# A change to a kernel

A Trainium2 kernel in raw Bass. Each change is traced through the code before it is run; then its result is given, and at the end why.

## The inputs

From the reference program:

~~~python
kernel_name = 'mk_gnn_resnorm_d2_gnn_r8_6564ee'
_drawn_inputs = setup_inputs
def setup_inputs(seed: int=0):
    np.random.seed(seed)
    _w = jnp.asarray
    def _rec_inputs():
        import jax
        import jax.numpy as jnp
        _gk = jax.random.key(seed)
        x = -0.000202 + 1 * jax.random.normal(jax.random.fold_in(_gk, 1), (12500, 256), jnp.float32)
        src = jax.random.randint(jax.random.fold_in(_gk, 2), (200000,), 0, 12500, jnp.int32)
        dst = jax.random.randint(jax.random.fold_in(_gk, 3), (200000,), 0, 12500, jnp.int32)
        _o = jnp.argsort(dst, stable=True)
        src = src[_o]
        dst = dst[_o]
        return (x, src, dst)
    x, src, dst = _rec_inputs()
    def _L0_gnn_setup():
        import jax, jax.numpy as jnp
        import numpy as np
        N_NODES = 3125
        N_EDGES = 50000
        D = 256
        key = jax.random.key(seed)
        k1, k2, k3, k4, k5 = jax.random.split(key, 5)
        feat = jax.random.normal(k1, (N_NODES, D), dtype=jnp.float32)
        src = jax.random.randint(k2, (N_EDGES,), 0, N_NODES, dtype=jnp.int32)
        dst = jax.random.randint(k3, (N_EDGES,), 0, N_NODES, dtype=jnp.int32)
        a = float(np.sqrt(6.0 / (D + D)))
        W1 = jax.random.uniform(k4, (D, D), minval=-a, maxval=a, dtype=jnp.float32)
        W2 = jax.random.uniform(k5, (D, D), minval=-a, maxval=a, dtype=jnp.float32)
        b = jnp.zeros((D,), dtype=jnp.float32)
        return {'feat': feat, 'W1': W1, 'W2': W2, 'b': b, 'src': src, 'dst': dst}
    _L0_gnn_all = _L0_gnn_setup()
    _L0_gnn_in = {k: v for k, v in _L0_gnn_all.items() if k in ('W1', 'W2', 'b')}
    del _L0_gnn_all
    def _L1_gnn_setup():
        import jax, jax.numpy as jnp
        import numpy as np
        N_NODES = 12500
        N_EDGES = 200000
        IN_DIM = 256
        OUT_DIM = 256
        key = jax.random.key(seed)
        k1, k2, k3 = jax.random.split(key, 3)
        x = jax.random.normal(k1, (N_NODES, IN_DIM), dtype=jnp.float32)
        limit = 0.1 * np.sqrt(6.0 / (IN_DIM + OUT_DIM))
        W = jax.random.uniform(k2, (OUT_DIM, IN_DIM), dtype=jnp.float32, minval=-limit, maxval=limit)
        b = jnp.zeros((OUT_DIM,), dtype=jnp.float32)
        edge_index = jax.random.randint(k3, (2, N_EDGES), 0, N_NODES, dtype=jnp.int64)
        return {'x': x, 'W': W, 'b': b, 'edge_index': edge_index}
    _L1_gnn_all = _L1_gnn_setup()
    _L1_gnn_in = {k: v for k, v in _L1_gnn_all.items() if k in ('W', 'b')}
    del _L1_gnn_all
    return {'x': x, 'src': src, 'dst': dst, 'L0_gnn_W1': _L0_gnn_in['W1'], 'L0_gnn_W2': _L0_gnn_in['W2'], 'L0_gnn_b': _L0_gnn_in['b'], 'L1_gnn_W': _L1_gnn_in['W'], 'L1_gnn_b': _L1_gnn_in['b']}
def setup_inputs(seed=0):
    import zlib
    import numpy as np
    out = dict(_drawn_inputs(seed))
    spreads = {'L0_gnn_b': (0.0, 0.8), 'L1_gnn_b': (0.0, 0.1)}
    factors = {'L0_gnn_W2': 3.893}
    for name, (base, spread) in spreads.items():
        noise = np.random.default_rng([zlib.crc32(name.encode()), seed]).standard_normal(out[name].shape)
        drawn = base * np.exp(spread * noise) if base else spread * noise
        out[name] = jnp.asarray(drawn.astype(out[name].dtype))
    for name, factor in factors.items():
        out[name] = (out[name] * factor).astype(out[name].dtype)
    return out
~~~

## The kernel

This version passes the check below. Parts that the changes do not touch are left out, as marked.

~~~python
import concourse.bass as bass
from concourse import mybir
from contextlib import ExitStack
F32, BF16, I32 = mybir.dt.float32, mybir.dt.bfloat16, mybir.dt.int32
ALU = mybir.AluOpType
ACT = mybir.ActivationFunctionType
AX = mybir.AxisListType
P = 128
D = 256
KF = D // P
NODES = 12500
EDGES = 200000
NW = -(-NODES // P)
NPAD = NW * P
LAST_ROWS = NODES - (NW - 1) * P
ROUNDS = NW // 2
U = 32
TILES = ROUNDS * U
GT = 8
GR = U // GT
GROUPS = TILES // GT
DW = D + 1
PITCH = 264
ACC_W = NW + 1
BLOCKS = -(-TILES // P)
# ... lines 26 to 31 left out
PAIR = 2
SB = 4
STEP_BATCHES = 72
STEP_TILES = STEP_BATCHES * SB
SRC_BATCHES = (TILES - STEP_TILES) // HB
SPANS = 8
# ... lines 38 to 53 stand in the diff
HAND_PAIRS = (ROUNDS - 2) // 2
# ... lines 55 to 61 stand in the diff
        def sb(name, shape, dt=F32):
            return ctx.enter_context(nc.sbuf_tensor(name, shape, dt))
        def sem(name):
            return ctx.enter_context(nc.semaphore(name))
        big = sb("big", [P, ACC_W * DW])
        acc = big[:, :].rearrange("p (w f) -> p w f", w=ACC_W)
        x_all = big[:, 0:NW * D].rearrange("p (w f) -> p w f", w=NW)
        ring = sb("ring", [P, U, PITCH])
        ring_flat = ring[:, :, :].rearrange("p u f -> p (u f)")
        nat = [ring_flat[:, n * BLOCKS * P:(n + 1) * BLOCKS * P] for n in range(2)]
        nat_i = [ring_flat[:, (2 + n) * BLOCKS * P:(3 + n) * BLOCKS * P].bitcast(I32) for n in range(2)]
        src_col = sb("src_col", [P, TILES + U], I32)
        dst_col = sb("dst_col", [P, TILES])
        dst_rel = sb("dst_rel", [P, TILES + AHEAD * GT])
# ... lines 76 to 82 stand in the diff
            "p (h a n c) -> p h a n c", h=2, a=HB // PAIR, c=PAIR)
        dst_hot = hot_space
        digit_t = hot_space[:, :, :, :].rearrange("p b t n -> p (b t n)")[:, 0:TILES].bitcast(I32)
# ... lines 86 to 91 left out
        idx = sb("idx", [P, U], I32)
        ident = sb("ident", [P, P])
# ... lines 94 to 98 left out
        lane = sb("lane", [P, 1])
# ... lines 100 to 106 left out
        gmin_i = sb("gmin_i", [BLOCKS, GPB], I32)
        bad = sb("bad", [BLOCKS, 4])
        flag = sb("flag", [1, 1], I32)
        base_row = sb("base_row", [1, BLOCKS * GPB], I32)
        block_row = sb("block_row", [1, BLOCKS * GPB], I32)
# ... lines 112 to 118 stand in the diff
        w2_s = sb("w2_s", [P, KF, D])
        wt_s = sb("wt_s", [P, KF, D])
        b0_s = sb("b0_s", [P, D])
        b1_s = sb("b1_s", [P, D])
        x_t = [sb(f"x_t{n}", [P, D]) for n in range(2)]
# ... lines 124 to 133 stand in the diff
        mv = sb("mv", [P, 2, 2])
        banks = ctx.enter_context(nc.psum_tensor("banks", [P, 8, 512], F32))
        def group_sum(buf):
            return banks[:, buf, 0:DW]
        hist = banks[:, 4, 0:HI]
# ... lines 139 to 144 stand in the diff
        edges_padded = sem("edges_padded")
        weights_loaded = sem("weights_loaded")
        x_loaded = sem("x_loaded")
# ... lines 148 to 156 left out
        bases_made = sem("bases_made")
        bases_stored = sem("bases_stored")
        bases_loaded = sem("bases_loaded")
# ... lines 160 to 168 left out
        steps_used = sem("steps_used")
        step_diffs_made = sem("step_diffs_made")
        counts_whole = sem("counts_whole")
# ... lines 172 to 182 stand in the diff
        acc_zeroed_act = sem("acc_zeroed_act")
        acc_zeroed = sem("acc_zeroed")
        idx_ready = sem("idx_ready")
        rows_in = [sem(f"rows_in{u}") for u in range(U)]
# ... lines 187 to 191 left out
        dst_hot_made = sem("dst_hot_made")
        groups_done = sem("groups_done")
        groups_added = sem("groups_added")
        act_turn = sem("act_turn")
# ... lines 196 to 221 left out
        def group_no(layer, i, k):
            return layer * GROUPS + i * GR + k
# ... lines 224 to 226 left out
        def _(sp):
            for s in range(2):
                sp.sem_inc(stored[s], 16)
            sp.wait_ge(edges_padded, 1)
            for n, edges in enumerate((src, dst)):
                whole = (BLOCKS - 1) * P
                v = nat_i[n].rearrange("p (b e) -> p b e", b=BLOCKS)
                sp.dma_start(v[:, 0:BLOCKS - 1, :],
                             edges[0:whole * P].rearrange("(b p e) -> p b e", p=P, e=P)).then_inc(edges_loaded[n], 16)
                sp.dma_start(v[0:FULL_TILES - whole, BLOCKS - 1, :],
                             edges[whole * P:FULL_TILES * P].rearrange("(p e) -> p e", e=P)).then_inc(edges_loaded[n], 16)
# ... lines 238 to 262 stand in the diff
                    sp.dma_start(x_t[s][:, :], rows).then_inc(x_in[s], 16)
                elif isinstance(w, int) and w == NW - 1:
                    sp.dma_start(x_t[s][0:LAST_ROWS, :], x[w * P:NODES, :]).then_inc(x_in[s], 16)
                else:
                    sp.dma_start(x_t[s][:, :], x[bass.ds(w * P, P), :]).then_inc(x_in[s], 16)
            def store(layer, m, w, s):
                sp.wait_ge(out_ready[s], node_no(layer, m) + 1)
                if layer == 0:
                    sp.dma_start(table[1][bass.ds(w * P, P), :], out_t[s][:, :]).then_inc(stored[s], 16)
                elif isinstance(w, int) and w == NW - 1:
                    sp.dma_start(out[w * P:NODES, :], out_t[s][0:LAST_ROWS, :]).then_inc(stored[s], 16)
# ... lines 274 to 281 left out
            def layer_end(layer):
                for s in range(2):
                    sp.wait_ge(stored[s], 16 * ((layer + 1) * ROUNDS + 1))
                if layer == 0:
                    sp.sem_inc(table1_whole, 1)
            def sum_rows(layer, s, w):
                sp.dma_start(sums_t[:, s, :], sums_dram[layer][bass.ds(w * P, P), :]).then_inc(sums_in, 16)
            hand_regs = [sp.alloc_register(f"hand_row{k}") for k in range(HAND_REGS)]
            def hand_no(layer, j):
                return layer * HAND_PAIRS + j
            def load_hand_idx(layer, j):
# ... lines 293 to 303 stand in the diff
                        sp.dma_start(hand[first + k:first + k + 1, :],
                                     table[layer][bass.ds(row, 1), :]).then_inc(hand_rows_in, 16)
            def hand_to_ring(layer, j):
                sp.wait_ge(hand_rows_in, 16 * P * (hand_no(layer, j) + 1))
                sp.wait_ge(groups_done, group_no(layer, 2 * j + 1, GR - 1) + 1)
                sp.dma_start(ring[:, HAND_U, 0:D], hand[:, :]).then_inc(hand_in_ring, 16)
# ... lines 310 to 317 left out
            sp.wait_ge(flag_made, 1)
            disordered = sp.value_load(flag[0:1, 0:1], min_val=0, max_val=1)
# ... lines 320 to 326 stand in the diff
                    gather_by_hand(layer, 0, 0)
                    gather_by_hand(layer, 0, 1)
                    load_hand_idx(layer, 1)
                    with sp.Fori(0, HAND_PAIRS - 2) as j:
                        hand_pair(layer, j)
                    next_pair(layer, 2 * HAND_PAIRS - 4)
                    hand_to_ring(layer, HAND_PAIRS - 2)
                    sp.wait_ge(hand_in_ring, 16 * (hand_no(layer, HAND_PAIRS - 2) + 1))
                    gather_by_hand(layer, HAND_PAIRS - 1, 0)
                    next_pair(layer, 2 * HAND_PAIRS - 3)
# ... lines 337 to 342 stand in the diff
                        store(layer, ROUNDS - 1, NW - 2 + s, s)
                    layer_end(layer)
            with sp.Else():
                sp.wait_ge(acc_zeroed, 1)
                for n in range(2):
                    sp.dma_start(sums_dram[n][0:NPAD, :].rearrange("(p w) f -> p (w f)", p=P),
                                 big[:, 0:NW * DW]).then_inc(sums_zeroed, 16)
                    sp.dma_start(sums_dram[n][NPAD:NPAD + P, :], zeros[:, :]).then_inc(sums_zeroed, 16)
# ... lines 351 to 367 left out
        def _(g):
# ... lines 369 to 387 left out
            nc.gpsimd.affine_select(out=ident[:, :], in_=ident[:, :], compare_op=ALU.not_equal, fill=1.0, base=0,
                                    pattern=[[-1, P]], channel_multiplier=1).then_inc(consts_made, 1)
            nc.gpsimd.affine_select(out=lower[:, :], in_=lower[:, :], compare_op=ALU.is_gt, fill=0.0, base=0,
                                    pattern=[[-1, P]], channel_multiplier=1).then_inc(consts_made, 1)
            for n, (value, offset) in enumerate(((0.25, 0), (-0.25, 1), (0.25, 1 - P))):
# ... lines 393 to 417 stand in the diff
            disordered = g.value_load(flag[0:1, 0:1], min_val=0, max_val=1)
            with g.If(disordered == 0):
# ... lines 420 to 441 stand in the diff
                        g.wait_ge(table1_whole, 1)
                    with g.Fori(0, TILES) as t:
                        g.wait_ge(one_idx_ready, layer * TILES + t + 1)
                        g.sem_inc(gather_turn, 1)
                        g.indirect_dma_start(ring[:, 0, 0:D], None, table[layer],
                                             bass.IndirectOffsetOnAxis(ap=idx[:, 0:1], axis=0)).then_inc(row_in, 16)
                        g.wait_ge(comb_ready, layer * TILES + t + 1)
                        g.sem_inc(gather_turn, 1)
                        g.indirect_dma_start(sums_dram[layer],
                                             bass.IndirectOffsetOnAxis(ap=idx[:, 1:2], axis=0), ring[:, 1, 0:DW], None,
                                             compute_op=ALU.add).then_inc(row_added, 16)
# ... lines 453 to 455 left out
        def _(act):
# ... lines 457 to 463 left out
            nc.scalar.copy(idx[:, :], src_col[:, 0:U]).then_inc(idx_ready, 4)
            def step_batch(n, third):
                act.wait_ge(steps_used, n + 1)
                act.sem_inc(act_turn, 1)
                for t in range(SB):
                    for digit, (first, size) in enumerate(((0, P), (P, HI))):
                        last = nc.scalar.activation(steps[:, third, t, first:first + size], columns[:, 0:size], ACT.Sign,
                                                    bias=step_digits[:, digit, bass.ds(n * SB + t, 1)], scale=-1.0)
                last.then_inc(steps_made, 1)
            act.wait_ge(step_digits_made, 1)
            with act.Fori(0, STEP_BATCHES // 3) as b:
                for third in range(3):
# ... lines 476 to 488 stand in the diff
                if c % 2 == 1:
                    act.wait_ge(table_stored[c], 16)
                    whole = big[:, first * D:end * D].rearrange("p (w f) -> p w f", f=D)
                    last = nc.scalar.copy(whole, zeros[:, 0:D].unsqueeze(1).to_broadcast([P, end - first, D]))
            last.then_inc(acc_zeroed_act, 1)
            def refill(layer, i, q):
                act.wait_ge(groups_done, group_no(layer, i, q) + 1)
                act.sem_inc(act_turn, 1)
                nc.scalar.copy(idx[:, q * QT:(q + 1) * QT],
                               src_col[:, bass.ds(i * U + U + q * QT, QT)]).then_inc(idx_ready, 1)
# ... lines 499 to 506 left out
            def take_turned(layer, m):
                parts = 2 if layer == 0 else 1
                for s in range(2):
# ... lines 510 to 512 left out
                    act.sem_inc(act_turn, 1)
                    nc.scalar.copy(a_t[s][:, 0:parts, :, :].rearrange("p h k n -> p (h k n)"),
                                   turned[s][:, 0:parts * D]).then_inc(a_ready[s], 1)
            def roots(layer, m):
                if layer == 0:
                    act.wait_ge(square_ready, m + 1)
# ... lines 519 to 525 stand in the diff
                            clear_sums(i - 1)
                        else:
                            act.wait_ge(groups_added, group_no(layer, i, LAST_K + 1) + SUMS)
                            take_sums(i - 1, acc[:, bass.ds(2 * i - 2, 2), :])
                        take_turned(layer, i - 1)
                    refill(layer, i, q)
                    if finish and q == LAST_K + 1:
                        roots(layer, i - 1)
            act.wait_ge(flag_made, 1)
            disordered = act.value_load(flag[0:1, 0:1], min_val=0, max_val=1)
            with act.If(disordered == 0):
                for c in range(len(X_CHUNKS)):
                    act.wait_ge(table_stored[c], 16)
                for layer in range(2):
# ... lines 540 to 547 stand in the diff
                        act.wait_ge(groups_added, 2 * GROUPS + SUMS)
                        take_sums(ROUNDS - 1, acc[:, NW - 2:NW, :])
                    take_turned(layer, ROUNDS - 1)
                    roots(layer, ROUNDS - 1)
            with act.Else():
                for layer in range(2):
                    with act.Fori(0, TILES) as t:
                        act.wait_ge(tile_over, layer * TILES + t + 1)
                        act.sem_inc(act_turn, 1)
                        nc.scalar.copy(idx[:, 0:1], src_col[:, bass.ds(t, 1)]).then_inc(one_idx_ready, 1)
# ... lines 558 to 564 left out
        def _(v):
            def ordered():
                v.drain()
            def hot_batch(n, batch, half):
                v.wait_ge(hot_used, n + 1)
                for digit, hots, size in ((src_lo, lo_hot, P), (src_hi, hi_hot, HI)):
                    vals = digit[:, bass.ds(batch * HB, HB)].rearrange("p (a c) -> p a c", c=PAIR)
                    shape = [P, HB // PAIR, size, PAIR]
                    last = nc.vector.tensor_tensor(hots[half], vals.unsqueeze(2).to_broadcast(shape),
# ... lines 574 to 596 left out
            for n, digit in enumerate((src_lo, src_hi)):
                last = nc.vector.tensor_scalar(step_digits[:, n, :], digit[:, TILES - STEP_TILES:TILES], 0.5, None,
# ... lines 599 to 607 left out
            for n, to in enumerate((gmin, gmax)):
                from_tiles = banks[0:BLOCKS, n, 0:P].rearrange("b (j t) -> b j t", t=GT)
                last = nc.vector.tensor_reduce(to[:, :], from_tiles, AX.X, (ALU.min, ALU.max)[n])
            last.then_inc(bounds_read, 1)
            ordered()
            nc.vector.tensor_copy(gmin_i[:, :], gmin[:, :]).then_inc(bases_made, 1)
# ... lines 614 to 617 left out
            nc.vector.tensor_tensor(step_rows[1][:, 0:1], step_sums[:, 0:1], step_rows[0][:, HI - 1:HI],
                                    ALU.add).then_inc(step_diffs_made, 1)
            v.wait_ge(counts_whole, 1)
            nc.vector.tensor_scalar(r[:, :], hist, 1.0, None, ALU.max).then_inc(degree_ready, 1)
# ... lines 622 to 628 stand in the diff
                ordered()
                v.wait_ge(x_scaled_act, c + 1)
                v.sem_inc(x_scaled, 1)
# ... lines 632 to 660 left out
            nc.vector.tensor_copy(dst_rel[:, TILES:TILES + AHEAD * GT], dst_rel[:, 0:AHEAD * GT])
            nc.vector.memset(ring[:, :, D:DW], 1.0).then_inc(ring_ones, 1)
            v.wait_ge(bases_spread, 1)
            for n, keep in enumerate((ALU.is_le, ALU.is_gt)):
# ... lines 665 to 695 stand in the diff
                two = bass.ds(2 * m, 2)
                nc.vector.scalar_tensor_tensor(pair[0], sums[:, :, D], 0.0, r[:, two], ALU.is_gt, ALU.mult)
                for s in range(2):
# ... lines 699 to 701 left out
                    nc.vector.tensor_tensor(halves[:, s, 1, :], x_t[s][:, :], sums[:, s, 0:D],
                                            ALU.mult).then_inc(mixed, 1)
# ... lines 704 to 739 left out
            def moments(layer, m):
# ... lines 741 to 756 left out
                v.sem_inc(var_ready, 1)
            def norm(layer, m):
                v.wait_ge(var_rooted, node_no(layer, m) + 1)
                nc.vector.reciprocal(pair[3], pair[3])
                ordered()
                for s in range(2):
# ... lines 763 to 774 stand in the diff
                    ordered()
                    if finish and k >= LAST_K:
                        done = acc[:, bass.ds(2 * i - 2, 2), :]
                        if k == LAST_K and layer == 0:
                            mix(i - 1, done)
                        if k == LAST_K + 1:
                            finish_sums(layer, i - 1, done)
                            moments(layer, i - 1)
                        if k == LAST_K + 2:
                            norm(layer, i - 1)
            v.wait_ge(w_copied, 1)
            v.wait_ge(weights_loaded, 96)
            v.wait_ge(flag_made, 1)
            disordered = v.value_load(flag[0:1, 0:1], min_val=0, max_val=1)
            with v.If(disordered == 0):
                v.wait_ge(acc_zeroed_act, 1)
                ordered()
# ... lines 792 to 799 stand in the diff
                    finish_sums(layer, ROUNDS - 1, acc[:, NW - 2:NW, :])
                    moments(layer, ROUNDS - 1)
                    norm(layer, ROUNDS - 1)
            with v.Else():
                v.wait_ge(acc_zeroed_act, 1)
                ordered()
                v.sem_inc(acc_zeroed, 1)
                for layer in range(2):
                    with v.Fori(0, TILES) as t:
                        n = layer * TILES + t
                        v.wait_ge(tile_over, n + 1)
                        nc.vector.tensor_copy(scal[:, 5:6], dst_col[:, bass.ds(t, 1)]).then_inc(dcol_ready, 1)
# ... lines 812 to 838 left out
        def _(pe):
# ... lines 840 to 843 left out
            def turn_edges(n):
                pe.wait_ge(edges_float, n + 1)
                for b in range(BLOCKS):
                    rows = P if b < BLOCKS - 1 else LAST_BLOCK_TILES
                    last = nc.tensor.transpose(banks[:, 4 * n + b // 4, (b % 4) * P:(b % 4) * P + rows],
                                               nat[n][0:rows, b * P:(b + 1) * P], ident[0:rows, 0:rows])
                last.then_inc(edges_turned, 1)
            def hist_batch(n, half, first, last_one):
                pe.wait_ge(hot_made, n + 1)
                for t in range(HB):
                    last = nc.tensor.matmul(hist, lo_hot[half][:, t // PAIR, :, t % PAIR],
# ... lines 855 to 857 left out
            def step_batch(n, third, first, last_one):
                pe.wait_ge(steps_made, n + 1)
                for t in range(SB):
                    last = nc.tensor.matmul(step_sums, steps[:, third, t, 0:P], steps[:, third, t, P:P + HI],
# ... lines 862 to 867 left out
            for n in range(2):
                last = nc.tensor.transpose(banks[0:BLOCKS, n, 0:P], bounds[:, n, :], ident[:, :])
# ... lines 870 to 879 left out
            with pe.Fori(1, SPANS - 1) as n:
                span(n, False, False)
            span(SPANS - 1, False, True)
# ... lines 883 to 896 stand in the diff
            pe.wait_ge(bases_float, 1)
            nc.tensor.matmul(banks[:, 7, P:P + GROUPS], ones[0:1, :], base_row_f[:, 0:GROUPS],
                             start=True, stop=True).then_inc(bases_spread, 1)
            def turn_halves(layer, m):
                for s in range(2):
# ... lines 902 to 905 left out
                    for h in range(2 if layer == 0 else 1):
                        for k in range(KF):
                            place = (h * KF + k) * P
                            last = nc.tensor.transpose(turned[s][:, place:place + P], halves[:, s, h, k * P:(k + 1) * P],
                                                       ident[:, :])
                    last.then_inc(halves_turned, 1)
            def products(layer, m):
                weights = (w1_s, w2_s) if layer == 0 else (wt_s,)
                for s in range(2):
                    pe.wait_ge(a_ready[s], node_no(layer, m) + 1)
                    parts = [(a_t[s][:, h, k, :], w[:, k, :]) for h, w in enumerate(weights) for k in range(KF)]
                    for n, (left, right) in enumerate(parts):
                        last = nc.tensor.matmul(project[s], left, right, start=n == 0, stop=n == len(parts) - 1)
# ... lines 919 to 931 stand in the diff
                            pe.wait_ge(rows_in[u], 16 * (rounds_before + 1))
# ... lines 933 to 943 stand in the diff
                            products(layer, i - 1)
            pe.wait_ge(r_made, 1)
            pe.wait_ge(w_copied, 1)
            pe.wait_ge(ring_ones, 1)
            pe.wait_ge(flag_made, 1)
# ... lines 949 to 959 stand in the diff
            with pe.Else():
                for layer in range(2):
                    with pe.Fori(0, TILES) as t:
# ... lines 963 to 991 left out
~~~

## The check

Each version is built for the chip and then run in the instruction-level simulator with its race detector on. The run must end, and the outputs must be finite and agree with the reference within bounds. A version can fail by a data race, a semaphore race, a deadlock, NaN or inf, wrong values, a read of memory that it has not written, or a refusal by the build. The simulator fills memory that was never written with NaN and refuses most reads of bytes that still belong to an earlier tile.

## Change 1, to the kernel above

~~~diff
--- before.py
+++ after.py
@@ -38,16 +38,23 @@
 HI = NW
 GPB = P // GT
 LAST_K = 1
+FIND_K = 0
+FIND_U = 8
 TURN_U = 20
 MIX_U = 24
 AHEAD = 3
 HOTS = 4
-SUMS = 4
+SUMS = 2
 QT = U // 4
 FINAL = -(-EDGES // P) - (ROUNDS - 1) * U
 X_CHUNKS = [(w, min(w + 14, NW)) for w in range(-8, NW, 14)]
 X_CHUNKS[0] = (0, X_CHUNKS[0][1])
-RAW = U
+KEPT = 3
+KEPT_ROUNDS = ROUNDS - 2
+KEPT_TILES = KEPT * KEPT_ROUNDS
+SLOTS = 16
+BASES_AT = 82
+KE = KEPT * P
 DUMP = NPAD
 HAND_U = U - 1
 HAND_REGS = 16
@@ -55,7 +62,7 @@
 def gnn(nc, x, src, dst, w1, w2, b0, wl, b1, out):
     table = [nc.dram_tensor("scaled_x", (NPAD, D), F32, kind="Internal").ap(),
              nc.dram_tensor("x1", (NPAD, D), F32, kind="Internal").ap()]
-    r_dram = nc.dram_tensor("r_table", (NPAD, 1), F32, kind="Internal").ap()
+    kept = nc.dram_tensor("kept_rows", (KEPT_ROUNDS, P, KEPT * D), F32, kind="Internal").ap()
     base_dram = nc.dram_tensor("group_bases", (BLOCKS * GPB,), I32, kind="Internal").ap()
     sums_dram = [nc.dram_tensor(f"sums{n}", (NPAD + P, DW), F32, kind="Internal").ap() for n in range(2)]
     with ExitStack() as ctx:
@@ -76,7 +83,10 @@
         src_lo = sb("src_lo", [P, TILES], BF16)
         src_hi = sb("src_hi", [P, TILES], BF16)
         hand = src_lo[:, 0:2 * D].bitcast(F32)
-        hand_idx = src_hi[0:1, 0:2 * P].bitcast(I32)
+        place_hot = dst_col[:, 0:KE]
+        place_low = dst_col[:, KE:2 * KE].bitcast(I32)
+        place_src = dst_col[:, 2 * KE:3 * KE].bitcast(I32)
+        hand_idx = dst_col[0:1, 3 * KE:3 * KE + P].bitcast(I32)
         count_to = sb("count_to", [P, P, PAIR], BF16)
         hot_space = sb("hot_space", [P, HOTS, GT, P])
         hot = hot_space[:, :, :, :].rearrange("p b t n -> p (b t n)").bitcast(BF16)[:, 0:2 * HB * (P + HI)].rearrange(
@@ -112,7 +122,7 @@
         base_row_f = sb("base_row_f", [1, BLOCKS * GPB])
         here_mask = sb("here_mask", [P, 2, GROUPS])
         r = sb("r", [P, NW])
-        r_edge = sb("r_edge", [P, RAW])
+        r_kept = sb("r_kept", [P, KEPT * (KEPT_ROUNDS + 1)])
         root = sb("root", [P, NW])
         columns = sb("columns", [P, P])
         w1_s = sb("w1_s", [P, KF, D])
@@ -124,10 +134,10 @@
         a_t = [sb(f"a_t{n}", [P, 2, KF, P]) for n in range(2)]
         out_t = [sb(f"out_t{n}", [P, D]) for n in range(2)]
         sums_t = sb("sums_t", [P, 2, DW])
+        block_hot = sums_t[:, :, :].rearrange("p s f -> p (s f)")[:, 0:KEPT * NW].rearrange("p (t n) -> p t n", t=KEPT)
         wl_s = [a_t[n][:, 0, :, :] for n in range(2)]
         e = [sb(f"e{n}", [P, D]) for n in range(2)]
         step_rows = [e[n][:, 0:HI] for n in range(2)]
-        r_rows = e[0][0:NW, 0:P]
         scal = sb("scal", [P, 8])
         pair = [scal[:, 2 * n:2 * n + 2] for n in range(4)]
         stats = sb("stats", [P, 2, 6])
@@ -139,6 +149,7 @@
         step_sums = banks[:, 3, 0:HI]
         turned = [banks[:, 4 + s, :] for s in range(2)]
         project = [banks[:, 6, s * D:(s + 1) * D] for s in range(2)]
+        found = banks[:, 2, 0:KEPT * NW].rearrange("p (t n) -> p t n", t=KEPT)
         lane_row = banks[:, 7, 0:P]
         consts_made = sem("consts_made")
         edges_loaded = [sem(f"edges_loaded{n}") for n in range(2)]
@@ -172,11 +183,15 @@
         degree_ready = sem("degree_ready")
         degree_rooted = sem("degree_rooted")
         r_made = sem("r_made")
-        r_turned = sem("r_turned")
-        r_rows_made = sem("r_rows_made")
-        r_stored = sem("r_stored")
+        early_in = [sem(f"early_in{n}") for n in range(SLOTS)]
+        kept_out = [sem(f"kept_out{n}") for n in range(SLOTS)]
+        kept_in = sem("kept_in")
+        kept_scaled = sem("kept_scaled")
+        places_in = sem("places_in")
+        places_made = sem("places_made")
+        places_found = sem("places_found")
+        r_kept_made = sem("r_kept_made")
         ring_ones = sem("ring_ones")
-        r_edges_in = [sem(f"r_edges_in{g}") for g in range(GR)]
         x_scaled_act = sem("x_scaled_act")
         x_scaled = sem("x_scaled")
         table_stored = [sem(f"table_stored{c}") for c in range(len(X_CHUNKS))]
@@ -238,25 +253,37 @@
                 sp.dma_start(v[FULL_TILES - whole:FULL_TILES - whole + 1, BLOCKS - 1, 0:LAST_EDGES],
                              edges[FULL_TILES * P:EDGES].rearrange("(p e) -> p e", p=1)).then_inc(edges_loaded[n], 16)
             sp.wait_ge(x_padded, 1)
-            x_rows = x[0:(NW - 1) * P, :].rearrange("(w p) f -> p w f", p=P)
-            sp.dma_start(x_all[:, 0:NW - 1, :], x_rows).then_inc(x_loaded, 16)
-            sp.dma_start(x_all[0:LAST_ROWS, NW - 1, :], x[(NW - 1) * P:NODES, :]).then_inc(x_loaded, 16)
-            sp.dma_start(w1_s[:, :, :], w1.rearrange("(k p) n -> p k n", p=P)).then_inc(weights_loaded, 16)
-            sp.dma_start(w2_s[:, :, :], w2.rearrange("(k p) n -> p k n", p=P)).then_inc(weights_loaded, 16)
-            sp.dma_start(wl_s[0].rearrange("p a b -> p (a b)"), wl[0:P, :]).then_inc(weights_loaded, 16)
-            sp.dma_start(wl_s[1].rearrange("p a b -> p (a b)"), wl[P:D, :]).then_inc(weights_loaded, 16)
-            sp.dma_start(b0_s[:, :], b0.rearrange("(a n) -> a n", a=1).to_broadcast([P, D])).then_inc(weights_loaded, 16)
-            sp.dma_start(b1_s[:, :], b1.rearrange("(a n) -> a n", a=1).to_broadcast([P, D])).then_inc(weights_loaded, 16)
-            sp.wait_ge(bases_made, 1)
-            sp.dma_start(base_dram.rearrange("(b j) -> b j", b=BLOCKS), gmin_i[:, :]).then_inc(bases_stored, 16)
-            sp.wait_ge(bases_stored, 16)
-            sp.dma_start(base_row[:, :], base_dram.rearrange("(a n) -> a n", a=1)).then_inc(bases_loaded, 16)
-            sp.wait_ge(r_rows_made, 1)
-            sp.dma_start(r_dram.rearrange("(w p) a -> w (p a)", p=P), r_rows).then_inc(r_stored, 16)
-            for c, (first, end) in enumerate(X_CHUNKS):
-                sp.wait_ge(x_scaled, c + 1)
-                sp.dma_start(table[0][first * P:end * P, :].rearrange("(w p) f -> p w f", p=P),
-                             x_all[:, first:end, :]).then_inc(table_stored[c], 16)
+            def load_x_chunk(first, end):
+                whole = min(end, NW - 1)
+                sp.dma_start(x_all[:, first:whole, :],
+                             x[first * P:whole * P, :].rearrange("(w p) f -> p w f", p=P)).then_inc(x_loaded, 16)
+                if end == NW:
+                    sp.dma_start(x_all[0:LAST_ROWS, NW - 1, :], x[(NW - 1) * P:NODES, :]).then_inc(x_loaded, 16)
+            def load_weights():
+                sp.dma_start(w1_s[:, :, :], w1.rearrange("(k p) n -> p k n", p=P)).then_inc(weights_loaded, 16)
+                sp.dma_start(w2_s[:, :, :], w2.rearrange("(k p) n -> p k n", p=P)).then_inc(weights_loaded, 16)
+                sp.dma_start(wl_s[0].rearrange("p a b -> p (a b)"), wl[0:P, :]).then_inc(weights_loaded, 16)
+                sp.dma_start(wl_s[1].rearrange("p a b -> p (a b)"), wl[P:D, :]).then_inc(weights_loaded, 16)
+                sp.dma_start(b0_s[:, :], b0.rearrange("(a n) -> a n", a=1).to_broadcast([P, D])).then_inc(weights_loaded, 16)
+                sp.dma_start(b1_s[:, :], b1.rearrange("(a n) -> a n", a=1).to_broadcast([P, D])).then_inc(weights_loaded, 16)
+            def pass_bases():
+                sp.wait_ge(bases_made, 1)
+                sp.dma_start(base_dram.rearrange("(b j) -> b j", b=BLOCKS), gmin_i[:, :]).then_inc(bases_stored, 16)
+                sp.wait_ge(bases_stored, 16)
+                sp.dma_start(base_row[:, :], base_dram.rearrange("(a n) -> a n", a=1)).then_inc(bases_loaded, 16)
+            def store_kept(n):
+                slot = n % SLOTS
+                sp.wait_ge(early_in[slot], 16 * (n // SLOTS + 1))
+                sp.dma_start(kept[n // KEPT, :, n % KEPT * D:(n % KEPT + 1) * D],
+                             ring[:, slot, 0:D]).then_inc(kept_out[slot], 16)
+            for n in range(KEPT_TILES):
+                store_kept(n)
+                if n % 4 == 1 and n // 4 < len(X_CHUNKS):
+                    load_x_chunk(*X_CHUNKS[n // 4])
+                if n == 4 * len(X_CHUNKS):
+                    load_weights()
+                if n == BASES_AT:
+                    pass_bases()
             def load_x(layer, m, w, s):
                 if layer == 1:
                     rows = table[1][bass.ds(w * P, P), :]
@@ -293,11 +320,22 @@
                 sp.dma_start(hand_idx[:, :],
                              src[bass.ds((2 * j + 2) * U * P + HAND_U * P, P)].rearrange("(a n) -> a n", a=1)
                              ).then_inc(hand_idx_in, 16)
+            def load_kept(i):
+                sp.wait_ge(groups_done, group_no(0, i - 1, 0) + 1)
+                sp.dma_start(ring[:, 0:KEPT, 0:D], kept[bass.ds(i - 1, 1), :, :].rearrange(
+                    "a p (t f) -> p (a t) f", t=KEPT)).then_inc(kept_in, 16)
+            def load_places(i):
+                sp.wait_ge(places_made, i)
+                sp.dma_start(place_src[:, :], src[bass.ds(i * U * P, KE)].rearrange("(a n) -> a n", a=1)
+                             .to_broadcast([P, KE])).then_inc(places_in, 16)
             def gather_by_hand(layer, j, half):
                 if half == 0:
                     sp.wait_ge(hand_idx_in, 16 * (hand_no(layer, j) + 1))
                     sp.sem_inc(sync_turn, 1)
                 for first in range(half * P // 2, (half + 1) * P // 2, HAND_REGS):
+                    if layer == 0 and first % (P // 2) == 2 * HAND_REGS:
+                        load_kept(2 * j + 1 + half)
+                        load_places(2 * j + 2 + half)
                     sp.load(hand_regs, hand_idx[0:1, first:first + HAND_REGS])
                     for k in range(HAND_REGS):
                         row = sp.snap(hand_regs[k], min_val=0, max_val=NODES - 1)
@@ -320,7 +358,11 @@
             with sp.If(disordered == 0):
                 for c in range(len(X_CHUNKS)):
                     sp.wait_ge(table_stored[c], 16)
+                sp.wait_ge(ring_ones, 1)
                 for layer in range(2):
+                    if layer == 0:
+                        sp.sem_inc(places_made, 1)
+                        load_places(1)
                     for s in range(2):
                         load_x(layer, 0, s, s)
                     load_hand_idx(layer, 0)
@@ -337,6 +379,8 @@
                     gather_by_hand(layer, HAND_PAIRS - 1, 1)
                     next_pair(layer, 2 * HAND_PAIRS - 2)
                     hand_to_ring(layer, HAND_PAIRS - 1)
+                    if layer == 0:
+                        load_kept(KEPT_ROUNDS)
                     for m in range(2 * HAND_PAIRS - 1, ROUNDS - 1):
                         next_pair(layer, m)
                     for s in range(2):
@@ -393,25 +437,25 @@
                 g.wait_ge(consts_made, 14 + n)
                 nc.gpsimd.affine_select(out=between[:, :], in_=between[:, :], compare_op=ALU.not_equal, fill=value,
                                         base=offset, pattern=[[-1, P]], channel_multiplier=1).then_inc(consts_made, 1)
-            def gather_quarter(layer, i, q, end=U):
+            def gather_quarter(layer, i, q, end=U, first=0):
                 g.wait_ge(idx_ready, (layer * ROUNDS + i) * 4 + q + 1)
                 g.sem_inc(gather_turn, 1)
-                for u in range(q * QT, min((q + 1) * QT, end)):
+                for u in range(max(q * QT, first), min((q + 1) * QT, end)):
                     g.indirect_dma_start(ring[:, u, 0:D], None, table[layer],
                                          bass.IndirectOffsetOnAxis(ap=idx[:, u:u + 1], axis=0)).then_inc(rows_in[u], 16)
-            def gather_raw(u):
-                g.indirect_dma_start(ring[:, u, 0:D], None, x,
-                                     bass.IndirectOffsetOnAxis(ap=idx[:, u:u + 1], axis=0)).then_inc(rows_in[u], 16)
-            def gather_r(u):
-                g.indirect_dma_start(r_edge[:, u:u + 1], None, r_dram,
-                                     bass.IndirectOffsetOnAxis(ap=idx[:, u:u + 1], axis=0)).then_inc(r_edges_in[u // GT], 16)
+            def gather_kept(n):
+                slot, tile = n % SLOTS, (n // KEPT + 1) * U + n % KEPT
+                if n >= SLOTS:
+                    g.wait_ge(kept_out[slot], 16 * (n // SLOTS))
+                g.indirect_dma_start(ring[:, slot, 0:D], None, x,
+                                     bass.IndirectOffsetOnAxis(ap=src_col[:, tile:tile + 1], axis=0)
+                                     ).then_inc(early_in[slot], 16)
             g.wait_ge(idx_ready, 4)
             g.wait_ge(step_digits_made, 1)
-            for u in range(RAW):
-                gather_raw(u)
-            g.wait_ge(r_stored, 16)
-            for u in range(RAW):
-                gather_r(u)
+            for n in range(KEPT_TILES):
+                gather_kept(n)
+            for slot in range(SLOTS):
+                g.wait_ge(kept_out[slot], 16 * len(range(slot, KEPT_TILES, SLOTS)))
             for c in range(len(X_CHUNKS)):
                 g.wait_ge(table_stored[c], 16)
             g.wait_ge(flag_made, 1)
@@ -420,22 +464,18 @@
                 for layer in range(2):
                     if layer == 1:
                         g.wait_ge(table1_whole, 1)
-                    for i in range(0 if layer == 1 else 1, 2):
+                    for i in range(2):
                         for q in range(4):
-                            gather_quarter(layer, i, q)
+                            gather_quarter(layer, i, q, first=KEPT if layer == 0 and i == 1 else 0)
                     with g.Fori(0, HAND_PAIRS) as j:
                         for q in range(4):
-                            gather_quarter(layer, 2 * j + 2, q, HAND_U)
+                            gather_quarter(layer, 2 * j + 2, q, HAND_U, first=0 if layer else KEPT)
                         for q in range(4):
-                            gather_quarter(layer, 2 * j + 3, q)
+                            gather_quarter(layer, 2 * j + 3, q, first=0 if layer else KEPT)
                     for q in range(4):
                         gather_quarter(layer, ROUNDS - 1, q, FINAL)
             with g.Else():
                 g.wait_ge(sums_zeroed, 64)
-                for u in range(RAW):
-                    g.wait_ge(rows_in[u], 16)
-                for k in range(GR):
-                    g.wait_ge(r_edges_in[k], 16 * GT)
                 g.sem_inc(tile_over, 1)
                 for layer in range(2):
                     if layer == 1:
@@ -476,13 +516,16 @@
                     step_batch(3 * b + third, third)
             act.wait_ge(degree_ready, 1)
             nc.scalar.activation(root[:, :], r[:, :], ACT.Sqrt).then_inc(degree_rooted, 1)
-            act.wait_ge(r_turned, 1)
-            nc.scalar.copy(r_rows, banks[0:NW, 2, 0:P]).then_inc(r_rows_made, 1)
-            act.wait_ge(x_loaded, 32)
+            act.wait_ge(x_loaded, 16 * (len(X_CHUNKS) + 1))
             for first, end in X_CHUNKS:
                 for w in range(end - (end - first) * 2 // 5, end):
                     last = nc.scalar.activation(x_all[:, w, :], x_all[:, w, :], ACT.Copy, scale=r[:, w:w + 1])
                 last.then_inc(x_scaled_act, 1)
+            for c, (first, end) in enumerate(X_CHUNKS):
+                act.wait_ge(x_scaled, c + 1)
+                act.sem_inc(act_turn, 1)
+                nc.scalar.dma_start(table[0][first * P:end * P, :].rearrange("(w p) f -> p w f", p=P),
+                                    x_all[:, first:end, :]).then_inc(table_stored[c], 16)
             act.wait_ge(w_turned, 1)
             nc.scalar.copy(wt_s[:, :, :], banks[:, 0, :].rearrange("p (k o) -> p k o", k=KF)).then_inc(w_copied, 1)
             for c, (first, end) in enumerate(X_CHUNKS):
@@ -519,7 +562,18 @@
                     nc.scalar.activation(pair[2], pair[1], ACT.Sqrt).then_inc(norm_ready, 1)
                 act.wait_ge(var_ready, node_no(layer, m) + 1)
                 nc.scalar.activation(pair[3], mv[:, :, 1], ACT.Sqrt, bias=epsilon[:, 0:1]).then_inc(var_rooted, 1)
-            def round_(layer, i, finish):
+            def scale_kept(i):
+                act.wait_ge(kept_in, 16 * i)
+                act.sem_inc(act_turn, 1)
+                act.wait_ge(r_kept_made, i)
+                act.sem_inc(act_turn, 1)
+                for u in range(KEPT):
+                    last = nc.scalar.activation(ring[:, u, 0:D], ring[:, u, 0:D], ACT.Copy,
+                                                scale=r_kept[:, bass.ds(i * KEPT + u, 1)])
+                last.then_inc(kept_scaled, 1)
+            def round_(layer, i, finish, with_kept=False):
+                if with_kept:
+                    scale_kept(i)
                 for q in range(4):
                     if finish and q == LAST_K + 1:
                         if layer == 0:
@@ -540,8 +594,9 @@
                     if layer == 1:
                         act.wait_ge(table1_whole, 1)
                     round_(layer, 0, False)
-                    with act.Fori(1, ROUNDS) as i:
-                        round_(layer, i, True)
+                    with act.Fori(1, ROUNDS - 1) as i:
+                        round_(layer, i, True, with_kept=layer == 0)
+                    round_(layer, ROUNDS - 1, True)
                     if layer == 0:
                         clear_sums(ROUNDS - 1)
                     else:
@@ -622,7 +677,7 @@
             v.wait_ge(degree_rooted, 1)
             nc.vector.reciprocal(r[:, :], root[:, :]).then_inc(r_made, 1)
             ordered()
-            v.wait_ge(x_loaded, 32)
+            v.wait_ge(x_loaded, 16 * (len(X_CHUNKS) + 1))
             for c, (first, end) in enumerate(X_CHUNKS):
                 for w in range(first, end - (end - first) * 2 // 5):
                     nc.vector.tensor_scalar(x_all[:, w, :], x_all[:, w, :], r[:, w:w + 1], None, ALU.mult)
@@ -665,31 +720,42 @@
                 nc.vector.tensor_scalar(here_mask[:, n, :], banks[:, 7, P:P + GROUPS], lane[:, 0:1], None, keep)
             nc.vector.tensor_copy(lane_row, count_to[:, :, 0])
             ordered()
-            def group_hot(first_tile, buf, raw=False):
+            def group_hot(first_tile, buf):
                 rel = dst_rel[:, bass.ds(first_tile, GT)].unsqueeze(2).to_broadcast([P, GT, P])
-                last = nc.vector.tensor_tensor(dst_hot[:, buf, :, :],
-                                               lane_row.unsqueeze(1).to_broadcast([P, GT, P]),
-                                               rel, ALU.is_equal)
-                if raw:
-                    v.wait_ge(r_edges_in[buf], 16 * GT)
-                    ordered()
-                    scale = r_edge[:, first_tile:first_tile + GT].unsqueeze(2).to_broadcast([P, GT, P])
-                    last = nc.vector.tensor_tensor(dst_hot[:, buf, :, :], dst_hot[:, buf, :, :], scale, ALU.mult)
-                last.then_inc(dst_hot_made, 1)
+                nc.vector.tensor_tensor(dst_hot[:, buf, :, :],
+                                        lane_row.unsqueeze(1).to_broadcast([P, GT, P]),
+                                        rel, ALU.is_equal).then_inc(dst_hot_made, 1)
+            def make_places(i):
+                v.wait_ge(places_in, 16 * i)
+                nc.vector.tensor_scalar(place_low[:, :], place_src[:, :], P - 1, None, ALU.bitwise_and)
+                ordered()
+                v.wait_ge(places_found, i)
+                nc.vector.tensor_scalar(place_hot[:, :], place_low[:, :], lane[:, 0:1], None,
+                                        ALU.is_equal).then_inc(places_made, 1)
+                blocks = src_hi[:, bass.ds(i * U, KEPT)].unsqueeze(2).to_broadcast([P, KEPT, NW])
+                nc.vector.tensor_tensor(block_hot, lane_row[:, 0:NW].unsqueeze(1).to_broadcast([P, KEPT, NW]),
+                                        blocks, ALU.is_equal)
+                ordered()
+            def find_r(i):
+                v.wait_ge(places_found, i + 1)
+                nc.vector.tensor_tensor(found, found, block_hot, ALU.mult)
+                ordered()
+                nc.vector.tensor_reduce(r_kept[:, bass.ds(i * KEPT, KEPT)], found, AX.X,
+                                        ALU.add).then_inc(r_kept_made, 1)
             nc.vector.memset(big[:, NW * D:ACC_W * DW], 0.0)
             for c, (first, end) in enumerate(X_CHUNKS):
                 if c % 2 == 0:
                     v.wait_ge(table_stored[c], 16)
                     nc.vector.memset(big[:, first * D:end * D], 0.0)
             for g in range(AHEAD):
-                group_hot(g * GT, g, raw=True)
+                group_hot(g * GT, g)
             def load_block(i, k):
                 return v.value_load(block_row[0:1, bass.ds(i * GR + k, 1)], min_val=0, max_val=NW - 1)
             def add_group(layer, i, k, block):
                 v.wait_ge(groups_done, group_no(layer, i, k) + 1)
                 for n in range(2):
                     here = big[:, bass.ds((block + n) * DW, DW)]
-                    last = nc.vector.scalar_tensor_tensor(here, group_sum(k), here_mask[:, n, bass.ds(i * GR + k, 1)],
+                    last = nc.vector.scalar_tensor_tensor(here, group_sum(k % SUMS), here_mask[:, n, bass.ds(i * GR + k, 1)],
                                                           here, ALU.mult, ALU.add)
                 last.then_inc(groups_added, 1)
             def mix(m, sums):
@@ -763,12 +829,15 @@
                     nc.vector.tensor_scalar(out_t[s][:, :], out_t[s][:, :], mv[:, s, 0:1], scal[:, 6 + s:7 + s],
                                             ALU.subtract, ALU.mult).then_inc(out_ready[s], 1)
                 ordered()
-            def round_(layer, i, finish):
+            def round_(layer, i, finish, find=False):
                 block = load_block(i, 0)
                 for k in range(GR):
                     first_tile = i * U + (k + AHEAD) * GT
-                    group_hot(first_tile, (k + AHEAD) % HOTS,
-                              raw=layer == 0 and isinstance(i, int) and first_tile < RAW)
+                    group_hot(first_tile, (k + AHEAD) % HOTS)
+                    if find and k == FIND_K:
+                        make_places(i + 1)
+                    if find and k == FIND_K + 1:
+                        find_r(i + 1)
                     add_group(layer, i, k, block)
                     if k < GR - 1:
                         block = load_block(i, k + 1)
@@ -792,8 +861,10 @@
                 for layer in range(2):
                     if layer == 1:
                         v.wait_ge(acc_zeroed, ROUNDS)
-                    round_(layer, 0, False)
-                    with v.Fori(1, ROUNDS) as i:
+                    round_(layer, 0, False, find=layer == 0)
+                    with v.Fori(1, KEPT_ROUNDS) as i:
+                        round_(layer, i, True, find=layer == 0)
+                    for i in range(KEPT_ROUNDS, ROUNDS):
                         round_(layer, i, True)
                     if layer == 0:
                         mix(ROUNDS - 1, acc[:, NW - 2:NW, :])
@@ -883,14 +954,11 @@
             pe.wait_ge(step_diffs_made, 1)
             nc.tensor.matmul(hist, between[:, :], step_rows[1], start=False, stop=True).then_inc(counts_whole, 1)
             pe.wait_ge(bounds_read, 1)
-            pe.wait_ge(r_made, 1)
-            nc.tensor.transpose(banks[0:NW, 2, 0:P], r[:, :], ident[:, :]).then_inc(r_turned, 1)
             pe.wait_ge(weights_loaded, 96)
             for o, half in enumerate(wl_s):
                 for k in range(KF):
                     last = nc.tensor.transpose(banks[:, 0, k * D + o * P:k * D + (o + 1) * P], half[:, k, :], ident[:, :])
             last.then_inc(w_turned, 1)
-            pe.wait_ge(r_rows_made, 1)
             pe.wait_ge(bad_counted, 1)
             nc.tensor.matmul(banks[0:1, 2, 0:1], bad[:, 0:1], ones[0:BLOCKS, 0:1],
                              start=True, stop=True).then_inc(bad_summed, 1)
@@ -919,13 +987,25 @@
                     last.then_inc(projected, 1)
             def pace():
                 pe.value_load(block_row[0:1, 0:1], min_val=0, max_val=NW - 1)
-            def round_(layer, i, finish, end=U, by_hand=False, pair_no=None):
+            def find_places(i):
+                pe.wait_ge(places_made, i + 1)
+                pe.wait_ge(r_kept_made, i - 1)
+                for t in range(KEPT):
+                    last = nc.tensor.matmul(found[:, t, :], place_hot[:, t * P:(t + 1) * P], r[:, :],
+                                            start=True, stop=True)
+                last.then_inc(places_found, 1)
+            def round_(layer, i, finish, end=U, by_hand=False, pair_no=None, with_kept=False, find=False):
                 for k in range(GR):
                     pe.wait_ge(dst_hot_made, group_no(layer, i, k) + 1)
                     pe.wait_ge(groups_added, group_no(layer, i, k) + 1)
                     tiles = range(k * GT, min((k + 1) * GT, end))
                     for u in tiles:
-                        if u == HAND_U and by_hand:
+                        if with_kept and u < KEPT:
+                            pe.wait_ge(kept_scaled, i)
+                        elif u < KEPT:
+                            rounds_before = (layer * 2 + i) if layer else (0 if isinstance(i, int) and i == 0 else 1)
+                            pe.wait_ge(rows_in[u], 16 * (rounds_before + 1))
+                        elif u == HAND_U and by_hand:
                             pe.wait_ge(hand_in_ring, 16 * (layer * HAND_PAIRS + pair_no + 1))
                         elif u == HAND_U:
                             rounds_before = layer * (HAND_PAIRS + 2) + (i if pair_no is None else pair_no + 2)
@@ -933,11 +1013,13 @@
                         else:
                             rounds_before = layer * (ROUNDS if u < FINAL else ROUNDS - 1) + i
                             pe.wait_ge(rows_in[u], 16 * (rounds_before + 1))
-                        last = nc.tensor.matmul(group_sum(k), dst_hot[:, k % HOTS, u - k * GT, :], ring[:, u, 0:DW],
+                        last = nc.tensor.matmul(group_sum(k % SUMS), dst_hot[:, k % HOTS, u - k * GT, :], ring[:, u, 0:DW],
                                                 start=u == tiles[0], stop=u == tiles[-1])
                         if u == tiles[-1]:
                             last.then_inc(groups_done, 1)
                         pace()
+                        if find and u == FIND_U - 1:
+                            find_places(i + 1)
                         if finish and u == TURN_U - 1:
                             turn_halves(layer, i - 1)
                         if finish and u == MIX_U - 1:
@@ -949,11 +1031,15 @@
             disordered = pe.value_load(flag[0:1, 0:1], min_val=0, max_val=1)
             with pe.If(disordered == 0):
                 for layer in range(2):
-                    round_(layer, 0, False)
-                    round_(layer, 1, True)
-                    with pe.Fori(0, HAND_PAIRS) as j:
-                        round_(layer, 2 * j + 2, True, by_hand=True, pair_no=j)
-                        round_(layer, 2 * j + 3, True, pair_no=j)
+                    first = layer == 0
+                    round_(layer, 0, False, find=first)
+                    round_(layer, 1, True, with_kept=first, find=first)
+                    with pe.Fori(0, HAND_PAIRS - 1) as j:
+                        round_(layer, 2 * j + 2, True, by_hand=True, pair_no=j, with_kept=first, find=first)
+                        round_(layer, 2 * j + 3, True, pair_no=j, with_kept=first, find=first)
+                    j = HAND_PAIRS - 1
+                    round_(layer, 2 * j + 2, True, by_hand=True, pair_no=j, with_kept=first, find=first)
+                    round_(layer, 2 * j + 3, True, pair_no=j, with_kept=first)
                     round_(layer, ROUNDS - 1, True, FINAL)
                     turn_halves(layer, ROUNDS - 1)
                     products(layer, ROUNDS - 1)
~~~

### Trace

1. The hunks in order.
   - Constants: SUMS 4→2; FIND_K, FIND_U, KEPT=3, KEPT_ROUNDS=ROUNDS-2, KEPT_TILES, SLOTS=16, BASES_AT=82, KE=384; RAW goes.
   - DRAM: `r_dram` goes, `kept` comes. `place_hot`, `place_low`, `place_src`, `hand_idx` alias `dst_col`; `r_kept` replaces `r_edge`; `block_hot` aliases `sums_t`; `found` lies in bank 2.
   - Semaphores: `early_in`, `kept_out`, `kept_in`, `kept_scaled`, `places_*`, `r_kept_made` come; `r_*` ones go.
   - SP: x loads are interleaved with `store_kept`; `load_kept`, `load_places` go inside `gather_by_hand`.
   - Pool: `gather_kept`, `first=KEPT`.
   - ACT: table stores, `scale_kept`.
   - DVE: `make_places`, `find_r`, `k % SUMS`. PE: `find_places`, new waits, `k % SUMS`.

2. Numbers: NW = 98, ROUNDS = 49, TILES = 1568, GROUPS = 196, GR = 4, KEPT_ROUNDS = 47, KEPT_TILES = 141, HAND_PAIRS = 23. X_CHUNKS: (0,6), (6,20), … (90,98), 8 chunks. `x_loaded` reaches 16*9; both waits ask 16*(8+1) = 144. Chunk loads fall at n = 1, 5, …, 29, weights at n = 32, bases at 82, all below 141. Each wait asks the total, so partial completions cannot mislead it.

3. Early gathers. Slot = n % 16. Gather n ≥ 16 waits `kept_out[slot] >= 16*(n//16)`; the store waits `early_in[slot] >= 16*(n//16+1)`. n = 16: the store of n = 0 gives 16. n = 140: slot 12, waits 128, the eight earlier stores. The final wait is 16*len(range(slot,141,16)): 9 for slots 0..12, 8 for 13..15. One DMA per slot is in flight, so counts are exact. The index is `src_col[:, tile]`, tile = (n//3+1)*32 + n%3, at most 47*32+2 = 1506. Pool waits `idx_ready >= 4`, from the ACT copy of `src_col[:, 0:U]`; `step_digits_made` follows too. Does `src_col` exist then? The passing code's copy of columns 0:32 reads `src_col`, and the digits span all tiles.

4. Does `ring` still hold raw edges when the gather writes slots 0..15? `nat`, `nat_i` occupy 4*13*128 = 6656 of 8448 columns. The old raw gathers wrote all 32 slots after the same two waits, so the region was already free. `ring_ones` writes columns D:DW only, and a store or gather takes 0:D. A new need: rows in ring before layer 0. Round 0 gathers now occur in the If, after Pool waits on every `kept_out`, so slot reuse is closed.

5. Round 0 indices: `idx` holds round 0 from the first copy; `gather_quarter(0, 0, q)` waits `idx_ready` 1..4. ACT's refill waits `groups_done >= group_no(0,0,q)+1`, after the tiles were consumed. In round 1, quarter 0 with first = 3 skips u = 0..2. `rows_in[0]` thus receives one increment in layer 0 (round 0). Quarters refill idx at 3 unread columns, harmless.

6. PE waits for u < 3. Layer 0 round 0: `rounds_before` = 0, waits 16. Rounds 1..47 wait `kept_scaled >= i`. Round 48: `layer*2+i` applies only if layer; here i = 48 gives 1, waits 32, from `gather_quarter(0,48,…)`. Layer 1 round 0: 2, waits 48, third increment. Consistent. Slots 3 and up: round i counts i. Slot 31 keeps its formula.
   Final quarter: FINAL = 1563-1536 = 27.

7. `load_kept(i)` waits `groups_done >= group_no(0,i-1,0)+1`, so group 0 of round i-1 has read ring 0..2. Calls: in pair j, half 0: `load_kept(2j+1)`; half 1: `load_kept(2j+2)`; last `load_kept(47)`. For j = 0..22 that gives 1..46, then 47. `kept_in` is waited at 16*i; the next load comes only after `groups_done` of round i, which needs `kept_scaled`. One in flight. `kept` data: stores complete? Pool waited `kept_out`, and `table_stored` was waited by SP. Does SP itself wait for the last `kept_out`? SP does not wait on `kept_out` in printed lines. But `load_kept(1)` waits `groups_done >= 1`; PE's group 0 needs `rows_in[0]`, whose gather Pool issued after all `kept_out` waits. Ordered transitively. Does `kept[bass.ds(i-1,1)]` with "a p (t f) -> p (a t) f" merge legally? a and t have counts 1 and 3; strides 98304 and 256. Merging a size-1 dim is normally accepted, and it is what the builder decides.

8. Round-48 gather of slots 0..2 follows `groups_done` through refill's idx wait, after round 47's quarter 0. `gather_quarter` writes ring u after `idx_ready`, itself after `groups_done(i-1,q)`. Closed.

9. Places. SP: `places_made` +1 initially, then `load_places(1)` waits 1. DVE `make_places(1)` (round 0, k = 0) waits `places_in >= 16`, makes `place_low`, waits `places_found >= 1`, makes `place_hot`, +1 → 2.
   Here is a question: `places_found` is waited at i, while PE increments it after `find_places`. PE `find_places(i+1)` in round 0 is `find_places(1)`: waits `places_made >= 2`, then increments once per call. So `make_places(1)` waits `places_found >= 1` and `find_places(1)` waits `places_made >= 2`: circular, unless something increments `places_found` first. No printed line does so, yet omitted lines could: `find_r(i)` waits `i+1`, so `places_found` is meant to start at 1, as `places_made` starts at 1 through `sp.sem_inc`. `r_kept_made` is waited at i-1, from zero.

10. Where could the seed be? The initial SP seed is for `places_made`. PE's seed `pe.sem_inc(places_found, 1)` would have to be an added line, and every added line stands in the diff. `places_found` is a new name, so lines outside the diff that pass before the change cannot name it. In the diff it appears as: its declaration; `v.wait_ge(places_found, i)`; `v.wait_ge(places_found, i + 1)`; `.then_inc(places_found, 1)`. Check that the matmul's `last.then_inc` is the only increment: the hunk of PE has `find_places` alone, and no `sem_inc`. The Pool and ACT hunks have none.

11. Run it by hand. DVE, layer 0, round 0, k = 0: `group_hot(24, 3)`, then `make_places(1)`: `places_in` = 16 passes; `place_low` written; `v.wait_ge(places_found, 1)` with value 0. DVE stops before `add_group(0, 0, 0)`. PE finishes group 0 (u = 0..7), `FIND_U - 1` = 7, calls `find_places(1)`: `pe.wait_ge(places_made, 2)` with value 1. The second increment comes only from DVE's `place_hot` instruction, after its wait. Could SP add one? Its `sem_inc(places_made, 1)` runs once, under `layer == 0`. Neither moves.

12. Can PE increment earlier on another path? `find_places` has one call site, in `round_` under `find`, and its first trip is round 0. `with_kept` does not touch the semaphore. SP then stalls at `load_kept(1)` or at `load_places(2)`; Pool at `idx_ready`; ACT at `groups_done`. Every engine stands. The semaphore starts at zero, like every other one whose first wait is satisfied by an explicit seed, such as `stored[s]` by `sp.sem_inc(stored[s], 16)`.

13. Remaining places. The `hand_idx` move to `dst_col` starts at column 1152, ends at 1280 < 1568; dst_col is read by the Else branch only there, an exclusive path, and by earlier casts. `found` in bank 2, columns 0:294, against `group_sum(k % 2)` in banks 0 and 1: no overlap. `SUMS` = 2 makes PE's `groups_added >= group_no+1` imply a seed of SUMS in an omitted line, which uses the constant as ACT's `+ SUMS` does. `tensor_tensor(found, found, block_hot)` has one PSUM input. `block_hot` has `lane_row` in PSUM and `src_hi` in SBUF: legal.

14. Weighing: the layout, slot counts and round counts hold. The pair of waits in steps 9 to 12 is met on the first round of layer 0 on every schedule, since inputs sorted by `dst` take the ordered branch. The forecast is a stop where DVE waits on `places_found` and PE on `places_made`, unless an added line outside the diff raises the former, which the diff form excludes.

Verdict before the run: it deadlocks (chance of passing: 6 in 100).

### Result

The version failed with a data race.

~~~text
RaceCondition: Single-core race (core 0)
WRITE(r) without proper synchronization with prior op READ(r) which is Activation instruction #582, but this WRITE is only synchronized with Activation instructions through #581.
Prior Instruction I-8331 : ACT Activation wait:S[x_loaded]>=144 out=[dt.float32@big_set+1024:[[25443, 128], [1, 256]]] in=[dt.float32@big_set+1024:[[25443, 128], [1, 256]], 0, dt.float32@r_set+4:[[98, 128], [1, 1]], 0] func=ActivationFunctionType.Copy 
Current Instruction I-8888 : DVE Reciprocal wait:S[degree_rooted]>=1 out=[dt.float32@r_set:[[98, 128], [1, 98]]] in=[dt.float32@root_set:[[98, 128], [1, 98]]]  update:S[r_made]++1
~~~

## Trying a fix

The write is DVE's `nc.vector.reciprocal(r[:, :], root[:, :])`, instruction I-8888; the read is ACT's scaling of `x_all` with `scale=r[:, w:w + 1]`, I-8331, number 582, which waits only for `x_loaded` at 144. ACT runs it without knowing that `r` is rooted. The change deleted `act.wait_ge(r_turned, 1)`, which PE signalled after its own `r_made` wait. ACT needs `r_made` before the first scaling; a DVE wait would order the old value instead. DVE's scaling follows its reciprocal through `ordered()`, and PE keeps a printed `r_made` wait. The dependency in trace steps 9 to 12 also lacks a valid start: `make_places(1)` needs one `places_found`, while `find_places(1)` needs the resulting `places_made`. Both DVE thresholds must fall by one, matching one increment per find.

~~~diff
--- before.py
+++ after.py
@@ -517,4 +517,5 @@
             act.wait_ge(degree_ready, 1)
             nc.scalar.activation(root[:, :], r[:, :], ACT.Sqrt).then_inc(degree_rooted, 1)
+            act.wait_ge(r_made, 1)
             act.wait_ge(x_loaded, 16 * (len(X_CHUNKS) + 1))
             for first, end in X_CHUNKS:
@@ -730,5 +731,5 @@
                 nc.vector.tensor_scalar(place_low[:, :], place_src[:, :], P - 1, None, ALU.bitwise_and)
                 ordered()
-                v.wait_ge(places_found, i)
+                v.wait_ge(places_found, i - 1)
                 nc.vector.tensor_scalar(place_hot[:, :], place_low[:, :], lane[:, 0:1], None,
                                         ALU.is_equal).then_inc(places_made, 1)
@@ -738,5 +739,5 @@
                 ordered()
             def find_r(i):
-                v.wait_ge(places_found, i + 1)
+                v.wait_ge(places_found, i)
                 nc.vector.tensor_tensor(found, found, block_hot, ALU.mult)
                 ordered()
~~~

ACT now scales only after the reciprocal completes, and DVE reaches that reciprocal without needing the scaling, so no cycle is added. For places, round 0 waits for 0, makes the masks, and then waits for find 1; later masks wait for the previous find. PE's wait on `r_kept_made` protects `found` likewise. The remaining risk is an alias of `dst_col` or `sums_t` used by a left-out line, or another ordering lost with the old transposes. Chance of passing: 66 in 100.

The patched version passed the check.

The patch cures the race, and the run ends with agreeing outputs; it was not run on a chip. No run tested the `places_found` hunks alone. "must fall by one" is too strong: seeding `places_found` with 1 would also meet both old thresholds. The lowered wait in `make_places` adds nothing, since `find_r(i - 1)` has already waited for that count. No part of the change is given up.

## Why change 1 failed

The Trainium skill's architecture page says that engines synchronise only through semaphores. Before the change, ScalarE's wait for `r_turned` carried that order: TensorE raised it with a transpose that followed `pe.wait_ge(r_made, 1)`. `x_loaded` speaks only for `x_all`. On a chip, a ScalarE that reads first scales x by the clipped degree instead of its inverse square root. For the second fault, in a ring of waits at least one first wait must be one that can pass without the rest of the ring, as with a seed or a zero threshold.

The trace in hindsight. Step 1 recorded "`r_*` ones go", which is too wide, since `r_made` stays, and no later step listed what the removed waits had ordered. Step 2 closed `x_loaded` on the load alone, without asking who writes the other operand, in `scale=r[:, w:w + 1]`.

The deadlock of steps 9 to 12 follows from the printed lines, but no run reached it: the race lies earlier in the program, before the `If`. The patched version lowers both thresholds and runs to its end. Step 14 therefore missed which fault is met first.

Step 5 is false in one count: `rows_in[0]` gets two increments in layer 0, in rounds 0 and 48, as step 6 then uses.

To carry over. When a change deletes a detour between engines, list everything that its waits ordered, the data that the detour read included, and check every operand of the instruction that followed, including the per-partition scale.
